# A change to a kernel

A Trainium2 kernel in raw Bass. Each change is traced through the code before it is run; then its result is given, and at the end why.

## The inputs

From the reference program:

~~~python
kernel_name = 'mk_gps_d2_gnn_r8_18c931'
~~~

The reference program's inputs, by name, type and shape:

~~~text
x: float32 [6250, 256]
src: int32 [100000]
dst: int32 [100000]
edge_weight: float32 [100000]
L0_gnn_W_l: float32 [256, 256]
L0_gnn_b_l: float32 [256]
L0_gnn_W_r: float32 [256, 256]
L0_gnn_b_r: float32 [256]
L0_gnn_att: float32 [8, 32]
L0_gnn_bias: float32 [256]
L0_mix_Wq: float32 [256, 256]
L0_mix_bq: float32 [256]
L0_mix_Wk: float32 [256, 256]
L0_mix_bk: float32 [256]
L0_mix_Wv: float32 [256, 256]
L0_mix_bv: float32 [256]
L0_mix_Wfc: float32 [256, 256]
L0_mix_bfc: float32 [256]
L0_ffn_Wg: float32 [256, 8]
L0_ffn_bg: float32 [8]
L0_ffn_W1: float32 [8, 256, 512]
L0_ffn_b1: float32 [8, 512]
L0_ffn_W2: float32 [8, 512, 256]
L0_ffn_b2: float32 [8, 256]
L1_gnn_W1: float32 [256, 64]
L1_gnn_b1: float32 [64]
L1_gnn_W2: float32 [64, 256]
L1_gnn_b2: float32 [256]
L1_mix_w_qkv: float32 [256, 768]
L1_mix_b_qkv: float32 [768]
L1_mix_kln_g: float32 [32]
L1_mix_kln_b: float32 [32]
L1_mix_vln_g: float32 [32]
L1_mix_vln_b: float32 [32]
L1_mix_w1: float32 [256, 256]
L1_mix_b1: float32 [256]
L1_mix_w2: float32 [256, 256]
L1_mix_b2: float32 [256]
L1_ffn_gate_w: float32 [256, 8]
L1_ffn_gate_b: float32 [8]
L1_ffn_w1: float32 [8, 256, 1024]
L1_ffn_b1: float32 [8, 1024]
L1_ffn_w2: float32 [8, 1024, 256]
L1_ffn_b2: float32 [8, 256]
~~~

## The kernel

This version passes the check below. Parts that the changes do not touch are left out, as marked.

~~~python
from contextlib import ExitStack
import numpy as np
import concourse.bass as bass
from concourse import mybir
ALU = mybir.AluOpType
ACT = mybir.ActivationFunctionType
AX = mybir.AxisListType
F32 = mybir.dt.float32
BF16 = mybir.dt.bfloat16
I32 = mybir.dt.int32
U32 = mybir.dt.uint32
P = 128
N = 6250
D = 256
# ... lines 15 to 17 left out
KC = D // P
# ... lines 19 to 23 left out
GS = 8
# ... lines 25 to 41 left out
MH = 64
NE = 8
# ... lines 44 to 48 left out
CT = (CAP + P - 1) // P
FMAX = 3.4028234e38
REG = NP + P
RW = 2 * D + 2
TW = D + 2
assert NS % CH == 0 and LAST < P and NB % 7 == 0
assert GS == 8 and RING % GS == 0 and 2 * NB * NE <= NS and 2 * NB * MH + RING * MH <= 2 * CL and TG == 2 * NB and NG > TG
class Chain:
    def __init__(self, eng, sem):
        self.eng, self.sem, self.base, self.n, self.first = eng, sem, 0, 0, 0
    def did(self, ins):
        ins.then_inc(self.sem, 1)
        self.n += 1
    def sync(self):
        self.eng.wait_ge(self.sem, self.base + self.n)
    def begin(self, per):
        self.first, self.per, self.n = self.base + self.n, per, 0
    def at(self, k):
        self.base, self.n = self.first + k * self.per, 0
# ... lines 68 to 70 left out
def pipeline(eng, count, unroll, *stages):
    stages = [(stage + (count,))[0:3] for stage in stages]
    most = max(lag for lag, _, _ in stages)
    def emit(k):
        for lag, work, n in stages:
            if 0 <= k - lag < n:
                work(k - lag, (k - lag) % unroll, (k - lag) // unroll)
    first = -(-most // unroll) + 1
    last = min(n for _, _, n in stages) // unroll
    if last - first < 2:
        first = last = 0
    for k in range(first * unroll):
        emit(k)
    if last > first:
        with eng.Fori(first, last) as i:
            for j in range(unroll):
                for lag, work, _ in stages:
                    work(i * unroll + (j - lag), (j - lag) % unroll, i + (j - lag) // unroll)
    for k in range(last * unroll, count + most):
        emit(k)
# ... lines 91 to 98 left out
def edge_steps(nc, m, a):
    with ExitStack() as ctx:
# ... lines 101 to 143 left out
        turned, turnedback, chain = m.sem("es_turned"), m.sem("es_turnedback"), m.sem("es_chain")
# ... lines 145 to 149 left out
        with nc.Block() as block:
            @block.sync
            def _(sp):
                tiles = a["dst"][0:(NT - 1) * P].rearrange("(t e) -> e t", e=P)
                sp.dma_start(ends[:, 0, 0:NT - 1], tiles[0:1, :], allow_slow_non_contiguous=True).then_inc(endsin, 16)
                sp.dma_start(ends[:, 1, 0:NT - 1], tiles[P - 1:P, :], allow_slow_non_contiguous=True).then_inc(endsin, 16)
# ... lines 156 to 168 left out
                sp.dma_start(m.btab_d.rearrange("(j p) -> p j", p=P), bint[:, :], allow_slow_non_contiguous=True).then_inc(stored, 16)
# ... lines 170 to 172 left out
                sp.dma_start(m.stab_d.rearrange("(j p) -> p j", p=P), sint[:, :], allow_slow_non_contiguous=True).then_inc(stored, 16)
                sp.wait_ge(planned, 4)
                sp.dma_start(m.need_d.rearrange("(j p) -> p j", p=P), nint[:, :], allow_slow_non_contiguous=True).then_inc(stored, 16)
# ... lines 176 to 187 left out
            def _(pool):
                nc.gpsimd.memset(m.ident[:, :], 0.0).then_inc(identset, 1)
# ... lines 190 to 201 left out
                for j in range(SJ):
                    at = bass.IndirectOffsetOnAxis(ap=tidx[:, j:j + 1], axis=0)
# ... lines 204 to 342 left out
def load_projections(act, m, a):
# ... lines 344 to 347 left out
    for out, w in ((bl[:, 0:D], "L0_gnn_b_l"), (br[:, 0:D], "L0_gnn_b_r")):
        act.dma_start(out, a[w].partition_broadcast(P)).then_inc(m.weighted, 16)
    for out, w in ((bcol[:, 0, :], "L0_gnn_b_l"), (bcol[:, 1, :], "L0_gnn_b_r")):
        act.dma_start(out, a[w].rearrange("(c p) -> p c", p=P), allow_slow_non_contiguous=True).then_inc(m.weighted, 16)
    act.dma_start(attc[:, :], a["L0_gnn_att"].rearrange("h c -> (h c)").rearrange("(c p) -> p c", p=P), allow_slow_non_contiguous=True).then_inc(m.weighted, 16)
def project_nodes(nc, m, a):
    with ExitStack() as ctx:
# ... lines 355 to 368 left out
        xt_ps, xl_ps, xr_ps, gram_ps = bank[0:2], bank[2:4], bank[4:6], bank[6:8]
# ... lines 370 to 375 left out
        with nc.Block() as block:
            @block.sync
            def _(sp):
# ... lines 379 to 382 left out
                sp.dma_start(m.need, ends_of_groups, allow_slow_non_contiguous=True).then_inc(m.stored, 16)
# ... lines 384 to 406 left out
            def _(dve):
# ... lines 408 to 447 left out
                ins.then_inc(s["consts"], 1)
            @block.scalar
            def _(act):
                finish_stats(None, act, 1, nc, m, st, None, s["var"], s["std"])
                def evacuate(k, u, r):
                    act.wait_ge(s["xt_made"], k + 1)
# ... lines 454 to 456 left out
                    nc.scalar.copy(xt[:, u, :], xt_ps[u][:, 0:D]).then_inc(s["xt_ready"], 1)
                pipeline(act, NB, 2, (0, evacuate))
            @block.tensor
            def _(pe):
# ... lines 461 to 471 left out
                def turn(k, u, r):
# ... lines 473 to 477 left out
                    last.then_inc(s["xt_made"], 1)
# ... lines 479 to 487 left out
                def gram(k, u, r):
                    rows = LAST if isinstance(k, int) and k == NB - 1 else P
                    first, final = isinstance(k, int) and k == 0, isinstance(k, int) and k == NB - 1
# ... lines 491 to 496 left out
def score_edges(nc, m, a):
    with ExitStack() as ctx:
# ... lines 499 to 518 left out
        with nc.Block() as block:
# ... lines 520 to 587 left out
            def _(act):
                act.dma_start(attb[:, :], a["L0_gnn_att"].rearrange("h c -> (h c)").partition_broadcast(P)).then_inc(s["att_in"], 16)
# ... lines 590 to 600 left out
                for g in range(CH + late):
                    spread(g, g % 2, g // 2)
                    if g >= late:
                        c = g - late
                        act.dma_start(key[c * H:(c + 1) * H, :], kd[c].partition_broadcast(H)).then_inc(s["keys"], 16)
# ... lines 606 to 625 left out
def normalise_edges(nc, m, a):
    with ExitStack() as ctx:
# ... lines 628 to 635 left out
        s = {n: m.sem("ne_" + n) for n in "blank blanked w ln logw turned back cols rowps rows colps exps exped unturned done chain".split()}
# ... lines 637 to 649 left out
        with nc.Block() as block:
            @block.gpsimd
            def _(pool):
                nc.gpsimd.memset(blank[:, :, 0:RW - 1], 0.0).then_inc(s["blank"], 1)
                nc.gpsimd.memset(blank[:, :, RW - 1:RW], 1.0e6).then_inc(s["blank"], 1)
# ... lines 655 to 676 left out
            def _(sp):
# ... lines 678 to 681 left out
                sp.dma_start(bq[:, :], a["L0_mix_bq"].rearrange("(c p) -> p c", p=P), allow_slow_non_contiguous=True).then_inc(s["weights"], 16)
                sp.dma_start(m.fbias[:, :], a["L0_gnn_bias"].partition_broadcast(P)).then_inc(s["weights"], 16)
                sp.dma_start(bfc[:, :], a["L0_mix_bfc"].partition_broadcast(P)).then_inc(s["weights"], 16)
                sp.wait_ge(s["blank"], 2)
                slots = m.buf1_d.rearrange("(q p b) d -> q p b d", p=P, b=16)
                for q in range(NE * CT // 16):
                    sp.dma_start(slots[q], blank[:, :, :].to_broadcast([P, 16, RW])).then_inc(s["blanked"], 16)
# ... lines 689 to 853 left out
def aggregate_edges(nc, m, a):
    with ExitStack() as ctx:
# ... lines 856 to 863 left out
        s = {n: m.sem("ae_" + n) for n in "in0 in1 in2 in3 oh_apart oh_ready low_ready high_ready ex_ready summed added zeroed".split()}
# ... lines 865 to 945 left out
def of_block(t, k):
    return t[:, bass.ds(k, 1), :].rearrange("p a d -> p (a d)")
def expert_weights0(nc, m, ctx):
    FC = F0 // P
# ... lines 950 to 954 left out
    m.b2_0 = ctx.enter_context(nc.sbuf_tensor("b2_0", [P, NE, D], F32))
def expert_loads0(m, a):
    part = lambda c: slice(c * P, (c + 1) * P)
    first = [(m.w1_0[:, c, e * F0:(e + 1) * F0], a["L0_ffn_W1"][e, part(c), :]) for c in range(KC) for e in range(NE)]
    second = [(m.w2_0[c][:, e * D:(e + 1) * D], a["L0_ffn_W2"][e, part(c), :]) for c in range(F0 // P) for e in range(NE)]
    biases = [(m.b1_0[:, e, :], a["L0_ffn_b1"][e].partition_broadcast(P)) for e in range(NE)]
    return first + second + biases
def attend_and_route0(nc, m, a):
    with ExitStack() as ctx:
# ... lines 964 to 967 left out
        RX = 7
        rden = sb("rden", [P, NB, H])
        xs3, xm3 = sb("xs", [P, 3, D]), sb("xm", [P, 3, D])
# ... lines 971 to 983 left out
        xs = [xs3[:, u, :] for u in range(3)] + [m.b2_0[:, u, :] for u in range(4)]
        xm = [xm3[:, u, :] for u in range(3)] + [m.b2_0[:, 4 + u, :] for u in range(4)]
        bank = [ctx.enter_context(nc.psum_tensor(f"ar_bank{i}", [P, 512], F32)) for i in range(8)]
        s = {n: m.sem("ar_" + n) for n in ("weights masks sqrt_in sqrt chain divided biased mixed res_ready stat var std "
                                           "xn_ready xt_made xt_ready g_made g_back counted totals t_ready f_ready slots sent0 sent1 "
                                           "experts biases ended blanked").split()}
        x_in, xm_in = [m.sem(f"ar_x{u}") for u in range(RX)], [m.sem(f"ar_xm{u}") for u in range(RX)]
# ... lines 991 to 999 left out
        with nc.Block() as block:
            @block.sync
            def _(sp):
                for k in range(NB):
# ... lines 1004 to 1007 left out
                    sp.dma_start(xs[k % RX][0:n, :], a["x"][k * P:k * P + n, :]).then_inc(x_in[k % RX], 16)
                    if k == 2:
                        sp.dma_start(wg[:, :, :], a["L0_ffn_Wg"].rearrange("(c p) n -> p c n", p=P)).then_inc(s["weights"], 16)
                        sp.dma_start(bg[:, :], a["L0_ffn_bg"].partition_broadcast(P)).then_inc(s["weights"], 16)
                sp.wait_ge(s["mixed"], NB)
                for e in range(NE):
                    sp.dma_start(m.b2_0[:, e, :], a["L0_ffn_b2"][e].partition_broadcast(P)).then_inc(s["biases"], 16)
# ... lines 1015 to 1022 left out
                sp.wait_ge(s["biases"], 16 * NE)
# ... lines 1024 to 1056 left out
            def _(dve):
# ... lines 1058 to 1066 left out
                def divide(k):
                    x = rows_of(k).rearrange("p (h c) -> p h c", h=H)
                    V.tensor_tensor(x, x, rden[:, k, :].unsqueeze(2).to_broadcast([P, H, HC]), ALU.mult).then_inc(s["divided"], 1)
# ... lines 1070 to 1117 left out
                def choose(g):
                    present = wide(valid[:, G * g:G * g + G])
                    dve.wait_ge(s["g_made"], G * (g + 1))
                    V.tensor_tensor(score[:, :, :], gates(g), bg[:, :].unsqueeze(1).to_broadcast([P, G, NE]), ALU.add).then_inc(s["g_back"], 1)
# ... lines 1122 to 1134 left out
                def place(g):
# ... lines 1136 to 1156 left out
                    V.tensor_tensor(m.slots[:, :, G * g:G * g + G], sf[:, :, :],
                                    absent[:, G * g:G * g + G].unsqueeze(1).to_broadcast([P, 2, G]), ALU.add).then_inc(s["slots"], 1)
# ... lines 1159 to 1221 left out
            def _(act):
# ... lines 1223 to 1225 left out
                def normal_turned(k):
                    act.wait_ge(s["xt_made"], k + 1)
# ... lines 1228 to 1243 left out
            def _(pe):
                def mix(k):
# ... lines 1246 to 1250 left out
                    pe.wait_ge(x_in[k % RX], 16 * (k // RX + 1))
                    nc.tensor.matmul(bank[k % 3][:, 0:D], m.ident[:, :], xs[k % RX], start=False, stop=True).then_inc(s["mixed"], 1)
                def turn_normal(k):
# ... lines 1254 to 1259 left out
                    last.then_inc(s["xt_made"], 1)
# ... lines 1261 to 1288 left out
def experts0(nc, m, a):
    with ExitStack() as ctx:
        def sb(name, shape, dt=F32):
            return ctx.enter_context(nc.sbuf_tensor("e0_" + name, shape, dt))
        FC = F0 // P
        w1, b1, w2, b2 = m.w1_0, m.b1_0, m.w2_0, m.b2_0
        xs, xt = sb("xs", [P, 2, TW]), sb("xt", [P, 2, D])
        which, idx = sb("which", [P, T0]), sb("idx", [P, T0], U32)
# ... lines 1297 to 1299 left out
        xt_ps, h_ps, ht_ps, y_ps = bank[0:2], bank[2:4], bank[4:6], bank[6:8]
        s = {n: m.sem("e0_" + n) for n in ("x0 x1 y0 y1 xt_made xt_ready h_made hb_ready hg_ready ht_made ht_ready "
                                           "y_made y_ready chosen indexed issued").split()}
        x_in, y_out = [s["x0"], s["x1"]], [s["y0"], s["y1"]]
        with nc.Block() as block:
            @block.sync
            def _(sp):
                row = []
                def load(j, u, r):
                    if at_least(j, 2):
                        sp.wait_ge(s["xt_made"], j - 1)
                        sp.wait_ge(s["indexed"], j - 1)
                    if u == 0:
                        row[:] = rows_at(nc, m, mybir.EngineType.SP, j, 2)
                    sp.dma_start(xs[:, u, :], m.buf0_d[bass.ds(row[u], P), :]).then_inc(x_in[u], 16)
                pipeline(sp, T0, 2, (0, load))
            @block.vector
            def _(dve):
                V = nc.vector
                def index(j, u, r):
                    dve.wait_ge(x_in[u], 16 * (r + 1))
                    V.tensor_scalar(which[:, bass.ds(j, 1)], xs[:, u, TW - 1:TW], m.erow[:, bass.ds(j, 1)], float(NP),
                                    ALU.not_equal, ALU.mult).then_inc(s["chosen"], 1)
                    dve.wait_ge(s["chosen"], j + 1)
                    V.tensor_tensor(idx[:, bass.ds(j, 1)], which[:, bass.ds(j, 1)], xs[:, u, TW - 2:TW - 1], ALU.add).then_inc(s["indexed"], 1)
                bias1_e = []
                def bias1(j, u, r):
# ... lines 1327 to 1332 left out
                    V.tensor_tensor(hb[:, :], h_ps[u][:, :], of_block(b1, e), ALU.add).then_inc(s["hb_ready"], 1)
                def turned(j, u, r):
                    dve.wait_ge(s["ht_made"], j + 1)
                    if at_least(j, 2):
                        dve.wait_ge(s["y_made"], j - 1)
                    V.tensor_copy(ht[:, u, :], ht_ps[u][:, :]).then_inc(s["ht_ready"], 1)
                bias2_e = []
                def bias2(j, u, r):
# ... lines 1341 to 1343 left out
                    dve.wait_ge(s["y_made"], j + 1)
                    if at_least(j, 2):
                        dve.wait_ge(y_out[u], 16 * r)
                    V.tensor_tensor(y[:, u, :], y_ps[u][:, 0:D], of_block(b2, e), ALU.add).then_inc(s["y_ready"], 1)
                pipeline(dve, T0, 2, (0, index), (2, bias1), (3, turned), (4, bias2))
            @block.gpsimd
            def _(pool):
                for j in range(T0):
                    pool.wait_ge(s["indexed"], j + 1)
                    pool.sem_inc(s["issued"], 1)
                    pool.wait_ge(s["y_ready"], j + 1)
                    nc.gpsimd.indirect_dma_start(m.y0_d, bass.IndirectOffsetOnAxis(ap=idx[:, j:j + 1], axis=0), y[:, j % 2, :], None,
                                                 bounds_check=2 * NP - 1, oob_is_err=False).then_inc(y_out[j % 2], 16)
                for u in range(2):
                    pool.wait_ge(y_out[u], 16 * T0 // 2)
            @block.scalar
            def _(act):
                def evacuate(j, u, r):
                    act.wait_ge(s["xt_made"], j + 1)
                    if at_least(j, 2):
                        act.wait_ge(s["h_made"], j - 1)
                    nc.scalar.copy(xt[:, u, :], xt_ps[u][:, 0:D]).then_inc(s["xt_ready"], 1)
# ... lines 1366 to 1372 left out
            def _(pe):
                def turn(j, u, r):
                    pe.wait_ge(x_in[u], 16 * (r + 1))
# ... lines 1376 to 1379 left out
                    last.then_inc(s["xt_made"], 1)
# ... lines 1381 to 1400 left out
                def down(j, u, r):
# ... lines 1402 to 1405 left out
                    if at_least(j, 2):
                        pe.wait_ge(s["y_ready"], j - 1)
# ... lines 1408 to 1410 left out
                    last.then_inc(s["y_made"], 1)
                pipeline(pe, T0, 2, (0, turn), (2, up), (4, down), (3, turn_h))
def combine_and_project(nc, m, a):
    with ExitStack() as ctx:
# ... lines 1415 to 1422 left out
        s = {n: m.sem("cp_" + n) for n in ("y0 y1 used stat chain weights var std xn_ready xt_made xt_ready "
# ... lines 1424 to 1427 left out
        with nc.Block() as block:
# ... lines 1429 to 1447 left out
            def _(dve):
# ... lines 1449 to 1451 left out
                def combine(g, u, r):
# ... lines 1453 to 1478 left out
                    for i in range(G):
                        k = g * G + i
                        if at_least(g, 1):
                            dve.wait_ge(s["xt_made"], k - (G - 1))
                        V.tensor_scalar(xn[:, i, :], of_block(m.acc, k)[:, 0:D], m.mean[:, bass.ds(k, 1)],
                                        m.rstd[:, bass.ds(k, 1)], ALU.subtract, ALU.mult).then_inc(s["xn_ready"], 1)
                def scale(g, u, r):
                    dve.wait_ge(s["h_made"], G * (g + 1))
                    V.tensor_tensor(m.table[:, bass.ds(g * G, G), :], bank[4 + u][:, 0:G * MH].rearrange("p (b n) -> p b n", n=MH),
                                    m.dinv[:, bass.ds(g * G, G)].unsqueeze(2).to_broadcast([P, G, MH]), ALU.mult).then_inc(s["t_ready"], 1)
                pipeline(dve, NGR, 2, (0, combine), (1, scale))
            @block.scalar
            def _(act):
                def finish(g, u, r):
                    act.wait_ge(s["var"], g + 1)
                    nc.scalar.activation(group(m.tmp1, g), group(m.tmp0, g), ACT.Sqrt).then_inc(s["std"], 1)
                    for i in range(G):
                        k = g * G + i
                        act.wait_ge(s["xt_made"], k + 1)
# ... lines 1498 to 1504 left out
            def _(pe):
                def turn(g, i):
# ... lines 1507 to 1512 left out
                    last.then_inc(s["xt_made"], 1)
# ... lines 1514 to 1529 left out
                pipeline(pe, NGR, 2, (0, work))
def convolve(nc, m, a, which):
    with ExitStack() as ctx:
# ... lines 1533 to 1539 left out
        s = {n: m.sem(f"v{which}_" + n) for n in "in0 in1 tiles_in oh_ready summed added started xt_in weights".split()}
# ... lines 1541 to 1543 left out
        if which == 0:
# ... lines 1545 to 1550 left out
            s.update({n: m.sem("v0_" + n) for n in ("chain centred kv_made kvb_ready squared summed16 var_ready std_ready rstd_ready "
                                                    "kn_ready kv_used scaled biased table stored sums_out").split()})
            mixed = s["kv_made"]
        else:
            w2, b2 = sb("w2", [P, KC, D]), sb("b2", [P, D])
            ht, xb = sb("ht", [P, KC, P]), sb("xb", [P, D])
            wqt, w1 = sb("wqt", [P, KC, D]), sb("w1", [P, KC, D])
            bq, b1 = sb("bq", [P, KC]), sb("b1", [P, KC])
# ... lines 1559 to 1562 left out
            s.update({n: m.sem("v1_" + n) for n in ("ht_made ht_ready out_made xn_ready xb_ready mixed res_ready "
                                                    "fold_in chain kvt t_made t_back m2_made folded").split()})
            mixed = s["ht_made"]
        with nc.Block() as block:
            @block.gpsimd
            def _(pool):
                for g in range(TG):
                    if g >= 2:
                        pool.wait_ge(landed[g % 2], 16 * GS * (g // 2))
                        pool.sem_inc(s["tiles_in"], 1)
# ... lines 1573 to 1577 left out
                for g in (TG - 2, TG - 1):
                    pool.wait_ge(landed[g % 2], 16 * (GS * (g // 2) + min(GS, NT - g * GS)))
                    pool.sem_inc(s["tiles_in"], 1)
            @block.sync
            def _(sp):
                if which == 0:
                    w = a["L1_mix_w_qkv"].rearrange("(c p) (h t d) -> c t p h d", p=P, h=H, t=3)
                    b = a["L1_mix_b_qkv"].rearrange("(h t d) -> t h d", h=H, t=3)
                    for t in range(2):
                        for c in range(KC):
                            sp.dma_start(wkv[:, c, t, :, :], w[c, 1 + t]).then_inc(s["weights"], 16)
                        sp.dma_start(bkv[:, t, :, :], b[1 + t].partition_broadcast(P)).then_inc(s["weights"], 16)
                    sp.dma_start(b1row[:, :], a["L1_gnn_b1"].partition_broadcast(P)).then_inc(s["weights"], 16)
                else:
                    for out, v in ((kg[:, :], a["L1_mix_kln_g"].partition_broadcast(P)), (kb[:, :], a["L1_mix_kln_b"].partition_broadcast(P)),
# ... lines 1593 to 1595 left out
                    for h in range(P // HC):
                        o = slice(h * HC, (h + 1) * HC)
                        for out, v in ((vg, "L1_mix_vln_g"), (vb, "L1_mix_vln_b")):
                            sp.dma_start(out[o, :], a[v].rearrange("(p c) -> p c", c=1), allow_slow_non_contiguous=True).then_inc(s["fold_in"], 16)
                    sp.dma_start(b1[:, :], a["L1_mix_b1"].rearrange("(c p) -> p c", p=P), allow_slow_non_contiguous=True).then_inc(s["fold_in"], 16)
                    for h in range(H):
                        p0 = h * HC % P
                        sp.dma_start(bq[p0:p0 + HC, h * HC // P:h * HC // P + 1],
                                     a["L1_mix_b_qkv"][3 * h * HC:(3 * h + 1) * HC].rearrange("(p c) -> p c", c=1),
                                     allow_slow_non_contiguous=True).then_inc(s["fold_in"], 16)
                    sp.dma_start(w2[:, :, :], a["L1_mix_w2"].rearrange("(c p) n -> p c n", p=P)).then_inc(s["weights"], 16)
                    sp.dma_start(b2[:, :], a["L1_mix_b2"].partition_broadcast(P)).then_inc(s["weights"], 16)
# ... lines 1608 to 1611 left out
                pipeline(sp, NB, 1, (0, load))
# ... lines 1613 to 1618 left out
            def _(dve):
# ... lines 1620 to 1623 left out
                if which == 0:
                    c = Chain(dve, s["chain"])
                    dve.wait_ge(s["weights"], 16 * (2 * (KC + 1) + 1))
                    for w, mean in [(wkv[:, q], wmean[:, q]) for q in range(KC)] + [(bkv, bmean)]:
                        for t in range(2):
                            c.did(V.tensor_reduce(mean[:, t, :], w[:, t, :, :], AX.X, ALU.add))
                            c.sync()
                            c.did(V.scalar_tensor_tensor(w[:, t, :, :], mean[:, t, :].unsqueeze(2).to_broadcast([P, H, HC]),
# ... lines 1632 to 1634 left out
                def one_hot(g, u):
                    if at_least(g, 2):
                        dve.wait_ge(s["summed"], g - 1)
                    V.tensor_tensor(oh[:, u, :, :], iota.unsqueeze(1).to_broadcast([P, GS, P]),
                                    m.dl[:, bass.ds(g * GS, GS)].unsqueeze(2).to_broadcast([P, GS, P]),
                                    ALU.is_equal).then_inc(s["oh_ready"], 1)
                def add(g, u):
                    dve.wait_ge(s["summed"], g + 1)
                    blocks = blocks_of(nc, m, mybir.EngineType.DVE, g * GS, GS)
                    for k in range(GS):
# ... lines 1645 to 1647 left out
                        V.tensor_tensor(of_block(m.agg, blocks[k]), of_block(m.agg, blocks[k]), bank[u][:, k * MH:(k + 1) * MH],
# ... lines 1649 to 1656 left out
                def scale(k, u, r):
# ... lines 1658 to 1663 left out
                    wide = rstd[:, :, :].unsqueeze(3).to_broadcast([P, 2, H, HC])
                    V.tensor_tensor(kn[:, :, 0:P].rearrange("p c (h d) -> p c h d", d=HC),
                                    kvb[:, 0, :, :].rearrange("p (c h) d -> p c h d", c=KC),
                                    rstd[:, 0, :].rearrange("p (c h) -> p c h", c=KC).unsqueeze(3).to_broadcast([P, KC, H // KC, HC]),
# ... lines 1668 to 1676 left out
                def normalise(k, u, r):
                    if at_least(k, 1):
                        dve.wait_ge(s["res_ready"], k)
                    V.tensor_scalar(xb[:, :], of_block(m.acc, k)[:, 0:D], m.mean[:, bass.ds(k, 1)], m.rstd[:, bass.ds(k, 1)],
                                    ALU.subtract, ALU.mult).then_inc(s["xn_ready"], 1)
                    dve.wait_ge(s["xn_ready"], k + 1)
                    V.tensor_tensor(xb[:, :], xb[:, :], b2[:, :], ALU.add).then_inc(s["xb_ready"], 1)
                def finish(k, u, r):
# ... lines 1685 to 1688 left out
                    res = of_block(m.acc, k)[:, 0:D]
                    V.tensor_tensor(res, res, xb[:, :], ALU.add).then_inc(s["res_ready"], 1)
                def refresh():
                    dve.wait_ge(s["added"], NS)
                    part = lambda t, c: t[:, 7 * c:7 * c + 7, :]
                    dinv = lambda c: m.dinv[:, 7 * c:7 * c + 7].unsqueeze(2).to_broadcast([P, 7, MH])
                    n = NB // 7
                    for c in range(n + 2):
                        if c < n:
                            V.tensor_tensor(part(m.agg, c), part(m.agg, c), dinv(c), ALU.mult).then_inc(s["scaled"], 1)
                        if 0 <= c - 1 < n:
                            dve.wait_ge(s["scaled"], c)
                            V.tensor_tensor(part(m.agg, c - 1), part(m.agg, c - 1), b1row[:, :].unsqueeze(1).to_broadcast([P, 7, MH]),
# ... lines 1702 to 1706 left out
                def fold():
                    c = Chain(dve, s["chain"])
                    wide = lambda row: row[:, :].unsqueeze(1).to_broadcast([P, P // HC, HC])
# ... lines 1710 to 1728 left out
                    V.tensor_tensor(m.c2[:, :], b1[:, :], bank[7][:, 0:KC], ALU.add).then_inc(s["folded"], 1)
                conv = ((0, lambda k, u, r: one_hot(2 * k, 0)), (1, lambda k, u, r: add(2 * k + 1, 1)),
                        (0, lambda k, u, r: one_hot(2 * k + 1, 1)), (0, lambda k, u, r: add(2 * k, 0)))
                if which == 0:
                    pipeline(dve, NR, 1, conv[0], conv[1], (1, variance, NB), conv[2], conv[3], (1, scale, NB), (0, add_bias, NB))
                    refresh()
                else:
                    fold()
                    dve.wait_ge(s["weights"], 32)
                    pipeline(dve, NR, 1, conv[0], conv[1], (1, normalise, NB), conv[2], conv[3], (1, finish, NB))
            @block.scalar
            def _(act):
# ... lines 1741 to 1757 left out
                if which == 0:
                    pipeline(act, NB, 1, (1, root), (0, square))
# ... lines 1760 to 1764 left out
                else:
                    act.wait_ge(s["folded"], 2)
                    pipeline(act, NB, 1, (0, gelu))
            @block.tensor
            def _(pe):
                def total(g, u):
# ... lines 1771 to 1774 left out
                    at = slots_of(nc, m, mybir.EngineType.PE, g * GS, GS)
                    pe.wait_ge(s["tiles_in"], tiles)
                    for k in range(GS):
                        last = nc.tensor.matmul(bank[u][:, k * MH:(k + 1) * MH], oh[:, u, k, :], of_block(rows, at[k]),
# ... lines 1779 to 1788 left out
                def sum_kv(k, u, r):
                    rows_ = LAST if isinstance(k, int) and k == NB - 1 else P
                    first, final = isinstance(k, int) and k == 0, isinstance(k, int) and k == NB - 1
                    pe.wait_ge(s["kn_ready"], 2 * k + 2)
                    for q in range(KC):
                        nc.tensor.matmul(bank[4 + q][:, 0:P + 1], vn[0:rows_, q * P:(q + 1) * P], kn[0:rows_, q, :],
                                         start=first, stop=final)
                        last = nc.tensor.matmul(bank[6 + q][:, 0:P], m.ones[0:rows_, :], kn[0:rows_, q, 0:P],
                                                start=first, stop=final)
# ... lines 1798 to 1815 left out
                if which == 0:
                    pe.wait_ge(s["centred"], 1)
                    pipeline(pe, NR, 1, even, (2, sum_kv, NB), (0, project, NB), odd)
                else:
# ... lines 1820 to 1835 left out
                    pipeline(pe, NR, 1, even, (1, down, NB), (0, up, NB), odd)
def finish_and_route1(nc, m, a):
    with ExitStack() as ctx:
# ... lines 1839 to 1844 left out
        xt, disp = sb("xt", [P, 4, D]), sb("disp", [P, 2, G, RW])
# ... lines 1846 to 1852 left out
        s = {n: m.sem("fr_" + n) for n in ("weights masks ones u_ready ut_made ut_ready made res_ready stat chain var std xn_ready "
                                           "xt_made xt_ready g_made g_back l_in exped counted totals t_ready p_ready r_ready slots "
                                           "sent0 sent1 experts res_out").split()}
# ... lines 1856 to 1864 left out
        with nc.Block() as block:
            @block.sync
            def _(sp):
# ... lines 1868 to 1871 left out
                sp.dma_start(bg[:, :], a["L1_ffn_gate_b"].partition_broadcast(P)).then_inc(s["weights"], 16)
                for g in range(NGR):
                    b0, b1 = G * g, min(G * g + G, NB - 1)
                    sp.wait_ge(s["res_ready"], G * (g + 1))
                    sp.dma_start(m.out[b0 * P:b1 * P, :].rearrange("(b p) d -> p b d", p=P), m.acc[:, b0:b1, 0:D]).then_inc(s["res_out"], 16)
# ... lines 1877 to 1879 left out
            def _(pool):
# ... lines 1881 to 1898 left out
                for g in range(NGR):
# ... lines 1900 to 1903 left out
                    for i in range(G):
                        k = G * g + i
                        nc.gpsimd.indirect_dma_start(m.buf1_d, bass.IndirectOffsetOnAxis(ap=m.slots[:, 0, k:k + 1], axis=0),
                                                     disp[:, g % 2, i, :], None, bounds_check=m.buf1_d.shape[0] - 1,
# ... lines 1908 to 1911 left out
            def _(dve):
                c = Chain(dve, s["chain"])
# ... lines 1914 to 1942 left out
                def normalise(g):
# ... lines 1944 to 1948 left out
                    V.tensor_copy(disp[:, g % 2, :, RW - 1], token[:, part]).then_inc(s["t_ready"], 1)
# ... lines 1950 to 1954 left out
                def choose(g):
                    part = slice(G * g, G * g + G)
                    wide = lambda t: t[:, :].unsqueeze(2).to_broadcast([P, G, NE])
                    e8 = m.e8[:, :].unsqueeze(1).to_broadcast([P, G, NE])
                    dve.wait_ge(s["g_made"], G * (g + 1))
                    V.tensor_tensor(score[:, :, :], gates(g), bg[:, :].unsqueeze(1).to_broadcast([P, G, NE]), ALU.add).then_inc(s["g_back"], 1)
# ... lines 1961 to 1972 left out
                    V.tensor_tensor(mask[:, :, :], mask[:, :, :], valid[:, part].unsqueeze(2).to_broadcast([P, G, NE]), ALU.mult)\
                        .then_inc(s["counted"], 1)
                def place(g):
# ... lines 1976 to 1990 left out
                    c.did(V.tensor_tensor(over[:, :, :], slot[:, :, :], limit[:, :].unsqueeze(1).to_broadcast([P, G, NE]), ALU.is_ge))
# ... lines 1992 to 2003 left out
                    V.tensor_copy(disp[:, g % 2, :, RW - 2], m.prob[:, part]).then_inc(s["p_ready"], 1)
# ... lines 2005 to 2025 left out
            def _(act):
# ... lines 2027 to 2034 left out
                def normal_turned(k):
                    act.wait_ge(s["xt_made"], k + 1)
# ... lines 2037 to 2064 left out
            def _(pe):
                def turn(k):
# ... lines 2067 to 2069 left out
                    nc.tensor.matmul(bank[k % 2][:, 0:P], us[:, k % 4, :], m.ident[:, :], start=True, stop=True).then_inc(s["ut_made"], 1)
# ... lines 2071 to 2075 left out
                def turn_normal(k):
# ... lines 2077 to 2079 left out
                    for q in range(KC):
                        last = nc.tensor.transpose(bank[4 + k % 2][:, q * P:(q + 1) * P],
                                                   disp[:, k // G % 2, k % G, q * P:(q + 1) * P], m.ident[:, :])
                    last.then_inc(s["xt_made"], 1)
# ... lines 2084 to 2107 left out
                    if g >= 1:
                        gate(G * g - 1)
                        pe.wait_ge(s["counted"], g)
                        if g >= 3:
                            pe.wait_ge(s["slots"], g - 2)
                        flat = mask[:, :, :].rearrange("p b e -> p (b e)")
                        nc.tensor.matmul(ranks(g - 1), tri[:, :], flat, start=True, stop=True)
                        nc.tensor.matmul(totals(g - 1), m.ones[:, :], flat, start=True, stop=True).then_inc(s["totals"], 1)
def weights1(m):
    W, at = KC * F1, NB * MH
    return (m.big0[:, at:at + 2 * W].rearrange("p (u c f) -> p u c f", u=2, c=KC),
            m.big0[:, at + 2 * W:at + 4 * W].rearrange("p (u f d) -> p u f d", u=2, d=D))
def load_expert_weights1(eng, m, a, u, e, loaded):
    w1, w2 = weights1(m)
    eng.dma_start(w1[:, u, :, :], a["L1_ffn_w1"][bass.ds(e, 1)].rearrange("a (c p) f -> p (a c) f", p=P)).then_inc(loaded, 16)
    eng.dma_start(w2[:, u, :, :], a["L1_ffn_w2"][bass.ds(e, 1)].rearrange("a (f p) d -> p (a f) d", p=P)).then_inc(loaded, 16)
def experts1(nc, m, a):
    with ExitStack() as ctx:
        def sb(name, shape, dt=F32):
            return ctx.enter_context(nc.sbuf_tensor("e1_" + name, shape, dt))
        FC, UT = F1 // P, CT // 2
        UR = UT * P
        used = (UR, CAP - UR)
        NU = 2 * NE
        w1, w2 = weights1(m)
        b1, b2 = sb("b1", [P, NE, FC]), sb("b2", [P, NE, D])
        b1e = sb("b1e", [P, 2, FC])
        room = [m.ex[:, i * UT * RW:(i + 1) * UT * RW] for i in range(3)] + [m.big0[:, 0:UT * RW]]
        xs, xt = [one.rearrange("p (t d) -> p t d", d=RW) for one in room], sb("xt", [P, KC, UR])
        ht, y = sb("ht", [P, FC, UR]), sb("y", [P, 2, UT, D])
        idx = sb("idx", [P, 2, UT], U32)
        consts, bad = sb("consts", [P, 3]), sb("bad", [P, 3, UT, D], mybir.dt.uint8)
# ... lines 2140 to 2158 stand in the diff
                        sp.wait_ge(s["down"], j - 2)
                        load_expert_weights1(sp, m, a, u, e, w_in[u])
                pipeline(sp, NU, 4, (0, load))
            @block.gpsimd
            def _(pool):
                def scatter(j, v, r):
# ... lines 2165 to 2173 stand in the diff
                for u in range(2):
                    pool.wait_ge(y_out[u], 16 * UT * NU // 2)
            @block.vector
            def _(dve):
                V = nc.vector
                def turned(j, v, r):
                    dve.wait_ge(s["xt_made"], j + 1)
                    if at_least(j, 1):
                        dve.wait_ge(s["h_made"], FC * j)
                    if v % 2 == 0:
                        if at_least(j, 4):
                            dve.wait_ge(s["h_ready"], FC * (j - 2))
# ... lines 2186 to 2192 stand in the diff
                    for t in range(UT):
                        dve.wait_ge(s["y_made"], UT * j + t + 1)
                        V.tensor_tensor(y[:, u, t, :], y_ps[(UT * v + t) % 2][:, 0:D], of_block(b2, e), ALU.add).then_inc(s["y_ready"], 1)
                    V.tensor_copy(idx[:, u, :], xs[v][:, :, RW - 1]).then_inc(s["indexed"], 1)
                    dve.wait_ge(s["y_ready"], UT * (j + 1))
                    c.at(j)
                    yu = y[:, u, :, :]
                    c.did(V.tensor_tensor(yu, yu, xs[v][:, :, 2 * D].unsqueeze(2).to_broadcast([P, UT, D]), ALU.mult))
                    c.sync()
                    c.did(V.tensor_tensor(bad[:, 0], yu, yu, ALU.not_equal))
                    c.did(V.tensor_scalar(bad[:, 1], yu, FMAX, None, ALU.is_gt))
                    c.did(V.tensor_scalar(bad[:, 2], yu, -FMAX, None, ALU.is_lt))
                    for i in range(3):
                        c.sync()
                        dve.sem_inc(s["issued"], 1)
                        c.did(V.copy_predicated(yu, bad[:, i], consts[:, i:i + 1].unsqueeze(2).to_broadcast([P, UT, D])))
                    c.sync()
                    V.tensor_tensor(yu, xs[v][:, :, D:2 * D], yu, ALU.add).then_inc(s["finished"], 1)
                c = Chain(dve, s["chain"])
                for i, v in enumerate((0.0, 10000.0, -10000.0)):
# ... lines 2213 to 2219 stand in the diff
                def relu(j, v, r):
                    if at_least(j, 1):
                        act.wait_ge(s["down"], j)
                    act.wait_ge(s["xt_ready"], KC * (j + 1))
                    for f in range(FC):
                        act.wait_ge(s["h_made"], FC * j + f + 1)
                        nc.scalar.activation(ht[:, f, 0:used[v % 2]], h_ps[f % 2][:, 0:used[v % 2]], ACT.Relu,
                                             bias=b1e[:, v // 2, f:f + 1]).then_inc(s["h_ready"], 1)
                pipeline(act, NU, 4, (0, relu))
# ... lines 2229 to 2235 stand in the diff
                        for t in range(UT):
                            last = nc.tensor.transpose(xt_ps[q][:, t * P:(t + 1) * P], xs[v][:, t, q * P:(q + 1) * P], m.ident[:, :])
                    last.then_inc(s["xt_made"], 1)
                def up(j, v, r):
                    u, n = v // 2, used[v % 2]
                    if v % 2 == 0 and at_least(j, 4):
                        pe.wait_ge(w_in[u], 32 * r)
                    pe.wait_ge(s["xt_ready"], KC * (j + 1))
                    for f in range(FC):
                        if f >= 2 or at_least(j, 1):
                            pe.wait_ge(s["h_ready"], FC * j + f - 1)
                        for q in range(KC):
                            last = nc.tensor.matmul(h_ps[f % 2][:, 0:n], w1[:, u, q, f * P:(f + 1) * P], xt[:, q, 0:n],
                                                    start=(q == 0), stop=(q == KC - 1))
                        last.then_inc(s["h_made"], 1)
                def down(j, v, r):
                    u = v // 2
                    pe.wait_ge(s["h_ready"], FC * (j + 1))
                    for t in range(UT):
                        if t >= 2 or at_least(j, 1):
                            pe.wait_ge(s["y_ready"], UT * j + t - 1)
                        for f in range(FC):
                            last = nc.tensor.matmul(y_ps[(UT * v + t) % 2][:, 0:D], ht[:, f, t * P:(t + 1) * P], w2[:, u, f, :],
                                                    start=(f == 0), stop=(f == FC - 1))
                        last.then_inc(s["y_made"], 1)
                    nc.tensor.transpose(xt_ps[0][0:1, 0:P], m.ident[:, 0:1], m.ident[:, :]).then_inc(s["down"], 1)
                pipeline(pe, NU, 4, (1, up), (0, turn), (1, down))
def memory(nc, ctx):
    m = Chip()
    def sb(name, shape, dt=F32):
        return ctx.enter_context(nc.sbuf_tensor(name, shape, dt))
    def dram(name, shape, dt=F32):
        return nc.dram_tensor(name, shape, dt).ap()
# ... lines 2269 to 2277 left out
    m.ident, m.iota, m.ones = sb("ident", [P, P]), sb("iota", [P, P]), sb("ones", [P, P])
# ... lines 2279 to 2287 left out
    m.buf1_d = dram("buf1_d", [NE * CT * P, RW])
# ... lines 2289 to 2354 left out
~~~

## The check

Each version is built for the chip and then run in the instruction-level simulator with its race detector on. The run must end, and the outputs must be finite and agree with the reference within bounds. A version can fail by a data race, a semaphore race, a deadlock, NaN or inf, wrong values, a read of memory that it has not written, or a refusal by the build. The simulator fills memory that was never written with NaN and refuses most reads of bytes that still belong to an earlier tile.

## Change 1, to the kernel above

~~~diff
--- before.py
+++ after.py
@@ -2140,19 +2140,23 @@
         bank = [ctx.enter_context(nc.psum_tensor(f"e1_bank{i}", [P, 512], F32)) for i in range(8)]
         xt_ps, h_ps, y_ps = bank[0:2], bank[2:5], bank[5:8]
         s = {n: m.sem("e1_" + n) for n in ("biases w0 w1 x0 x1 x2 x3 y0 y1 xt_made xt_ready h_made h_ready down "
-                                           "y_made y_ready indexed finished issued chain").split()}
+                                           "y_made y_ready indexed finished issued chain first0 first1 first2 first3 tile_ready").split()}
         w_in, y_out = [s["w0"], s["w1"]], [s["y0"], s["y1"]]
         x_in = [s[f"x{u}"] for u in range(4)]
         with nc.Block() as block:
             @block.sync
             def _(sp):
-                sp.dma_start(b1[:, :, :], a["L1_ffn_b1"].rearrange("e (f p) -> p e f", p=P), allow_slow_non_contiguous=True)\
-                    .then_inc(s["biases"], 16)
-                sp.dma_start(b2[:, :, :].rearrange("p e f -> p (e f)"), a["L1_ffn_b2"].rearrange("e f -> (e f)").partition_broadcast(P))\
-                    .then_inc(s["biases"], 16)
                 def load(j, v, r):
                     if at_least(j, 4):
                         sp.wait_ge(s["finished"], j - 3)
+                    if isinstance(j, int) and j == 0:
+                        for t in range(UT):
+                            sp.dma_start(xs[v][:, t, :], m.buf1_d[t * P:(t + 1) * P, :]).then_inc(s[f"first{t}"], 16)
+                        sp.dma_start(b1[:, :, :], a["L1_ffn_b1"].rearrange("e (f p) -> p e f", p=P), allow_slow_non_contiguous=True)\
+                            .then_inc(s["biases"], 16)
+                        for e in range(NE):
+                            sp.dma_start(b2[:, e, :], a["L1_ffn_b2"][e].partition_broadcast(P)).then_inc(s["biases"], 16)
+                        return
                     sp.dma_start(xs[v], m.buf1_d[bass.ds(j * UR, UR), :].rearrange("(t p) d -> p t d", p=P)).then_inc(x_in[v], 16)
                     if v % 2 == 0 and at_least(j, 4):
                         u, e = v // 2, 2 * r + v // 2
@@ -2165,9 +2169,13 @@
                     u = v % 2
                     pool.wait_ge(s["indexed"], j + 1)
                     pool.sem_inc(s["issued"], 1)
-                    pool.wait_ge(s["finished"], j + 1)
-                    pool.sem_inc(s["issued"], 1)
+                    last = isinstance(j, int) and j == NU - 1
+                    if not last:
+                        pool.wait_ge(s["finished"], j + 1)
+                        pool.sem_inc(s["issued"], 1)
                     for t in range(UT):
+                        if last:
+                            pool.wait_ge(s["tile_ready"], t + 1)
                         nc.gpsimd.indirect_dma_start(m.out, bass.IndirectOffsetOnAxis(ap=idx[:, u, t:t + 1], axis=0),
                                                      y[:, u, t, :], None, bounds_check=N - 1, oob_is_err=False).then_inc(y_out[u], 16)
                 pipeline(pool, NU, 4, (0, scatter))
@@ -2186,7 +2194,30 @@
                         V.tensor_copy(b1e[:, v // 2, :], of_block(b1, 2 * r + v // 2))
                     for q in range(KC):
                         V.tensor_copy(xt[:, q, :], xt_ps[q][:, :]).then_inc(s["xt_ready"], 1)
+                def finish_by_tile(j, v, r):
+                    e, u = 2 * r + v // 2, v % 2
+                    dve.wait_ge(y_out[u], 16 * UT * (2 * r + v // 2))
+                    V.tensor_copy(idx[:, u, :], xs[v][:, :, RW - 1]).then_inc(s["indexed"], 1)
+                    for t in range(UT):
+                        yt = y[:, u, t, :]
+                        dve.wait_ge(s["y_made"], UT * j + t + 1)
+                        V.tensor_tensor(yt, y_ps[(UT * v + t) % 2][:, 0:D], of_block(b2, e), ALU.add).then_inc(s["y_ready"], 1)
+                        dve.wait_ge(s["y_ready"], UT * j + t + 1)
+                        c.did(V.tensor_tensor(yt, yt, xs[v][:, t, 2 * D:2 * D + 1].to_broadcast([P, D]), ALU.mult))
+                        c.sync()
+                        c.did(V.tensor_tensor(bad[:, 0, t, :], yt, yt, ALU.not_equal))
+                        c.did(V.tensor_scalar(bad[:, 1, t, :], yt, FMAX, None, ALU.is_gt))
+                        c.did(V.tensor_scalar(bad[:, 2, t, :], yt, -FMAX, None, ALU.is_lt))
+                        for i in range(3):
+                            c.sync()
+                            c.did(V.copy_predicated(yt, bad[:, i, t, :], consts[:, i:i + 1].to_broadcast([P, D])))
+                        c.sync()
+                        V.tensor_tensor(yt, xs[v][:, t, D:2 * D], yt, ALU.add).then_inc(s["tile_ready"], 1)
                 def finish(j, v, r):
+                    if isinstance(j, int) and j == NU - 1:
+                        c.at(j)
+                        finish_by_tile(j, v, r)
+                        return
                     e, u = 2 * r + v // 2, v % 2
                     if at_least(j, 2):
                         dve.wait_ge(y_out[u], 16 * UT * (2 * r + v // 2))
@@ -2213,7 +2244,7 @@
                     c.did(V.memset(consts[:, i:i + 1], v))
                 c.sync()
                 c.begin(7)
-                dve.wait_ge(s["biases"], 32)
+                dve.wait_ge(s["biases"], 16 * (NE + 1))
                 pipeline(dve, NU, 4, (0, turned), (1, finish))
             @block.scalar
             def _(act):
@@ -2229,7 +2260,14 @@
             @block.tensor
             def _(pe):
                 def turn(j, v, r):
-                    pe.wait_ge(x_in[v], 16 * (r + 1))
+                    if isinstance(j, int) and j == 0:
+                        for t in range(UT):
+                            pe.wait_ge(s[f"first{t}"], 16)
+                            for q in range(KC):
+                                last = nc.tensor.transpose(xt_ps[q][:, t * P:(t + 1) * P], xs[v][:, t, q * P:(q + 1) * P], m.ident[:, :])
+                        last.then_inc(s["xt_made"], 1)
+                        return
+                    pe.wait_ge(x_in[v], 16 * (r + 1) if v else 16 * r)
                     if at_least(j, 1):
                         pe.wait_ge(s["xt_ready"], KC * j)
                     for q in range(KC):
~~~

### Trace

1. The hunks, in order.
- Hunk 1: five new semaphores (`first0`..`first3`, `tile_ready`). On SP, the `b1`/`b2` loads move into `load` at j = 0 and `b2` splits into NE loads. Load 0 of `xs[0]` becomes UT loads on `first{t}`.
- Hunk 2: `scatter` on Pool gets a `last` case that skips the wait on `finished` and waits on `tile_ready` per tile.
- Hunk 3: on DVE a new `finish_by_tile` (`y`, `idx`, `bad`, `y_ready`, chain, `tile_ready`), taken by `finish` at integer j = NU-1.
- Hunk 4: the wait on `biases` goes from 32 to `16 * (NE + 1)`.
- Hunk 5: PE `turn` at j = 0 waits on `first{t}`; the other waits on `x_in` are recounted.

2. Shapes. `xt` is `[P, KC, UR]` and is filled with `V.tensor_copy(xt[:, q, :], xt_ps[q][:, :])` from a 512-column bank, so UR = 512 and UT = 4. The four names `first0`..`first3` therefore cover `range(UT)`. NU = 16. `experts1` has `bank[0:2]`, `bank[2:5]`, `bank[5:8]` as before. SBUF does not grow.

3. The pipeline by hand, since the special cases depend on `isinstance(j, int)`. `first = -(-most // unroll) + 1` and `last = n // unroll = 4`.
- SP, `(0, load)`: most = 0, first = 1. Integers j = 0..3 are emitted; the runtime loop `eng.Fori(1, 4)` covers j = 4..15; `range(16, 16)` is empty.
- Pool, `(0, scatter)`: the same, so integers 0..3, then symbolic 4..15, then nothing.
- DVE, `(0, turned), (1, finish)`: most = 1, first = 2. `range(8)` emits `turned` 0..7 and `finish` 0..6. `last - first` = 2, which is not below 2, so the loop runs i = 2, 3 and covers `turned` 8..15 and `finish` 7..14. Then `range(16, 17)` emits k = 16: `finish(15)` with an integer.
- PE: most = 1, so `turn(0)` is an integer.

4. Hunk 1, loads. Does j = 0 really take the new branch? Yes, it is an integer in the prologue. It issues four loads of `m.buf1_d[t*P:(t+1)*P, :]`, the same rows the old `(t p) d` view gave, into `xs[0][:, t, :]`, each with its own semaphore. Then come `b1` and eight `b2` rows. The `return` skips only the weights reload, which needs `at_least(j, 4)` anyway. Increments to `biases`: 16 + 8 × 16 = 144 = `16 * (NE + 1)`. The full total is awaited, so no partial count is trusted, as the Trainium skill's DMA page requires when several DMAs share a semaphore. Closed.

5. Hunk 5, the counts. `x_in[0]` now receives 16 from each of j = 4, 8, 12 only. For v = 0 the wait is `16 * r`: r = 1 gives 16, r = 3 gives 48, matching. For v = 1..3 the count stays `16 * (r + 1)`. In `turn(0)` each tile is transposed after its `first{t}` reaches 16. The last transpose increments `xt_made` once, so DVE's `xt_made >= j + 1` is still met; the skill states that matmuls complete in program order. DVE reads of `xs[0]` in `finish(0)` come after `y_made`, hence after PE saw all four loads. Closed.

6. Hunk 3, `finish_by_tile` at j = 15: v = 3, r = 3, u = 1, e = 7. The wait `16 * UT * (2 * r + v // 2)` is 16 × 4 × 7 = 448. Scatters on `y_out[1]` before it are j = 1, 3, ..., 13: seven times four DMAs times 16 = 448. So `idx[:, 1]` and `y[:, 1]` are free when rewritten.

7. The chain there. `c.at(15)` sets the base to first + 105. Each earlier `finish` makes 1 + 3 + 3 = 7 increments, so 15 × 7 = 105 have been issued. Each tile adds 7 and `c.sync()` follows the running total before every dependent step. The `y_ready` wait is `4*15 + t + 1`, met by the add just issued. `bad[:, i, t, :]` is a distinct slice per tile, and the previous `finish` synced on its last `copy_predicated`, which read `bad`. PE's `down` for t ≥ 1 needs `y_ready >= 60 + t - 1`, met by earlier tiles. The body can run to its end.

8. What does that body signal? Its final add is `V.tensor_tensor(yt, xs[v][:, t, D:2 * D], yt, ALU.add).then_inc(s["tile_ready"], 1)`. The `return` in `finish` skips the line with `.then_inc(s["finished"], 1)`. So `finished` gets one increment for each of j = 0..14: a final value of 15. `tile_ready` ends at 4.

9. Hunk 2, who consumes these? `last = isinstance(j, int) and j == NU - 1`. By step 3 Pool meets j = 15 only inside `Fori`, as `i * unroll + 3` with i the loop's runtime value. Could that be a Python integer? `pipeline` itself separates Python `emit(k)` from a runtime `with eng.Fori(...)`, and other stages use the same `isinstance(k, int)` test to tell the two apart. So `last` is False in every copy of the body that is built: integers 0..3 differ from 15, and the loop copies are not integers.

10. Consequence. Pool's loop body keeps `pool.wait_ge(s["finished"], j + 1)`. At i = 3, v = 3 this waits for `finished >= 16`. Its `indexed >= 16` is met, because `finish_by_tile` does increment `indexed`. `finished` stops at 15 by step 8, and the printed code has no other incrementer of it. Pool stops there for ever; the four last scatters are never issued, and `pool.wait_ge(y_out[1], 16 * UT * NU // 2)`, that is 512, could not be met either, since `y_out[1]` rests at 448.

11. Other waits on `finished`: SP's `finished >= j - 3` reaches at most 12, so SP ends. PE, ACT and DVE end too. Only Pool is stuck. It is not a timing matter: every schedule gives 15 against 16.

12. Remaining suspicion: could a race or a bad value be raised earlier? `issued` gets increments from two engines, but no printed line waits on it. The new DVE operands are `[P, D]` views in SBUF, with one PSUM input in the bias add. `m.sem`'s allocation is left out, so whether five more names fit cannot be totalled. Steps 4 to 7 found every new access ordered.

13. Weighing: the certain fault is the mismatch between DVE, whose lag of 1 puts job 15 in the integer epilogue, and Pool, whose lag of 0 keeps it in the runtime loop. The last job signals `tile_ready` while Pool waits on `finished >= 16`. The forecast is a hang in the last scatter.

Verdict before the run: it deadlocks (chance of passing: 3 in 100).

### Result

The version deadlocked.

~~~text
DeadlockException: Deadlock detected!
simulate(): machine quiescent with 5 timeline(s) still parked — deadlock:
  The program has branches, so an instruction said to be still to come may never run.
  Core 0: PL is stuck at I-25155 (EventSemaphore, just before kernel.py:2179): e1_finished (Sem117) is 15 and must be >= 16. Everything found on this core that adds to it has run; DVE I-25695 (TensorTensor, kernel.py:2241) is the last in program order.
  Core 0: SP is stuck at I-27029 (EventSemaphore): barrier_Pool_Activation_PE_DVE_SP_release (Sem97) is 0 and must be >= 1. PL I-27032 (EventSemaphore) would add 4, but comes 15 instructions after I-25155, where PL is stuck.
  Core 0: ACT is stuck at I-27023 (EventSemaphore): barrier_Pool_Activation_PE_DVE_SP_release (Sem97) is 0 and must be >= 1. PL I-27032 (EventSemaphore) would add 4, but comes 15 instructions after I-25155, where PL is stuck.
  Core 0: DVE is stuck at I-27027 (EventSemaphore, just after kernel.py:2215): barrier_Pool_Activation_PE_DVE_SP_release (Sem97) is 0 and must be >= 1. PL I-27032 (EventSemaphore) would add 4, but comes 15 instructions after I-25155, where PL is stuck.
  Core 0: PE is stuck at I-27025 (EventSemaphore, just after kernel.py:2299): barrier_Pool_Activation_PE_DVE_SP_release (Sem97) is 0 and must be >= 1. PL I-27032 (EventSemaphore) would add 4, but comes 15 instructions after I-25155, where PL is stuck.
~~~

## Trying a fix

Steps 9 and 10 found this: Pool, parked at I-25155, needs `e1_finished` to be 16, but DVE left it at 15. Pool's lag of 0 hides job 15 from `last`. A lag of 1 supplies an integer 15 and keeps the hand-over by tile.

~~~diff
--- before.py
+++ after.py
@@ -2179,5 +2179,5 @@
                         nc.gpsimd.indirect_dma_start(m.out, bass.IndirectOffsetOnAxis(ap=idx[:, u, t:t + 1], axis=0),
                                                      y[:, u, t, :], None, bounds_check=N - 1, oob_is_err=False).then_inc(y_out[u], 16)
-                pipeline(pool, NU, 4, (0, scatter))
+                pipeline(pool, NU, 4, (1, scatter))
                 for u in range(2):
                     pool.wait_ge(y_out[u], 16 * UT * NU // 2)
~~~

With lag 1, Pool emits jobs 0 to 6 as integers, 7 to 14 in the loop and 15 in the epilogue, so `last` holds once. Its four waits need `tile_ready` 1 to 4, all supplied, and `y_out[1]` then reaches 512. Order and buffers stay the same: `u` still alternates and `r` is unused. A fault in the last scatters, never yet run, could still show, but `indexed` and `tile_ready` order their reads. Chance of passing: 90 in 100.

The patched version passed the check.

The run confirms that the hang is gone and that the last four scatters run with no race or wrong value found; the patched version was not run on a chip. The patch cures the fault: `scatter(15)` reaches the tail as an integer and waits for `tile_ready` tile by tile. No hand-over or overlap of the change is given up. Adding to `finished` after the last tile would also end the hang, but would leave `Pool` waiting for the whole job.

## Why change 1 failed

The rule is in the code of `pipeline`: a job is a Python integer in the prologue and the tail, and which jobs fall there depends on the unroll and on the lags and counts of that engine's own stages. Before the change every `finish` added to `finished`, so an integer and a loop value gave the same wait. The code makes the wait unsatisfiable, so a chip would hang as well (not run).

The trace in hindsight. The trace's forecast was right. Steps 3 and 8 to 10 decided it.

Step 4 is false in "The `return` skips only the weights reload": it also skips the whole-buffer load with its `x_in[v]` increment, which step 5 then counts correctly. Step 11 is false in "Only Pool is stuck": the message has five timelines parked, the other four at a barrier release that waits on PL.

Step 9 inferred the type of the loop value from `pipeline` without seeing `Fori`; the stop of PL fits it, and so does the pass of the patched version, in which job 15 is in the tail. Step 12 left the semaphore allocation open; the build went through, and the patched version keeps all five names.

To carry over. When a special case is chosen by `isinstance(j, int)` inside a software pipeline, expand the prologue, loop and tail for each engine with its own unroll, lags and stage counts, and check that the producer and the consumer both meet that job as an integer before moving its signal to another semaphore.
